# A change to a kernel

A Trainium2 kernel in raw Bass. Each change is traced through the code before it is run; then its result is given, and at the end why.

## The inputs

From the reference program:

~~~python
kernel_name = 'mk_seq_postln_d2_jaxref_r8_2ad373'
~~~

The reference program's inputs, by name, type and shape:

~~~text
L0_attn_x: float32 [1, 1024, 256]
L0_attn_Wq: float32 [16, 256, 16]
L0_attn_bq: float32 [16, 16]
L0_attn_Wk: float32 [16, 256, 16]
L0_attn_bk: float32 [16, 16]
L0_attn_Wv: float32 [16, 256, 16]
L0_attn_bv: float32 [16, 16]
L0_attn_Wo: float32 [256, 256]
L0_attn_bo: float32 [256]
L0_ffn_w_router: float32 [8, 256]
L0_ffn_wg: float32 [8, 128, 256]
L0_ffn_wu: float32 [8, 128, 256]
L0_ffn_wd: float32 [8, 256, 128]
L0_ffn_sw_gate: float32 [512, 256]
L0_ffn_sw_up: float32 [512, 256]
L0_ffn_sw_down: float32 [256, 512]
L0_ffn_gate_w: float32 [1, 256]
L1_attn_wq: float32 [256, 256]
L1_attn_wk: float32 [256, 256]
L1_attn_wv: float32 [256, 256]
L1_attn_wo: float32 [256, 256]
L1_ffn_Wg: float32 [256, 4]
L1_ffn_bg: float32 [4]
L1_ffn_W1: float32 [4, 256, 1024]
L1_ffn_W2: float32 [4, 1024, 256]
~~~

## The kernel

This version passes the check below. Parts that the changes do not touch are left out, as marked.

~~~python
from contextlib import ExitStack
import numpy as np
import concourse.bass as bass
from concourse import mybir
F32 = mybir.dt.float32
F32R = mybir.dt.float32r
BF16 = mybir.dt.bfloat16
ALU = mybir.AluOpType
ACT = mybir.ActivationFunctionType
AX = mybir.AxisListType
P = 128
T = 1024
D = 256
H = 16
HD = D // H
NT = T // P
KD = D // P
HALF = 512
# ... lines 19 to 27 left out
CAP = T // E1
MT1 = H1 // P
C_ID, C_CM, C_CMT, C_T8, C_T4, C_IOTA, C_SLOT, C_TRI, C_END = 0, 128, 256, 384, 448, 464, 720, 722, 850
ROWS = 3 * HD
SIDE = P // 2
# ... lines 33 to 39 stand in the diff
        self.nc, self.numbers = nc, []
    def __call__(self, name):
        sem = self.enter_context(self.nc.semaphore(name))
        self.numbers.append(sem.num)
        return sem
    def clear(self):
# ... lines 46 to 48 left out
        with self.nc.Block() as block:
            @block.sync
            def _(sp):
                for start, end in zip(starts, ends):
                    sp.sem_clear(range(start, end))
def product(pe, out, lhs, rhs, first, last):
    (lh, ll), (rh, rl) = lhs, rhs
    pe.matmul(out, lh, rl, start=first, stop=False, skip_group_check=True)
    pe.matmul(out, ll, rh, start=False, stop=False, skip_group_check=True)
    return pe.matmul(out, lh, rh, start=False, stop=last, skip_group_check=True)
def load_and_split(nc, mem, dram):
    with ExitStack() as ctx:
        sem = lambda name: mem["semaphore"](name)
# ... lines 62 to 65 left out
        x_high, w_high, low_done, preset = sem("x_high"), sem("w_high"), sem("low_done"), sem("preset")
        block = ctx.enter_context(nc.Block())
        @block.sync
        def _(sp):
            for k in range(KD):
                sp.dma_start(x_raw[:, k, :], dram["x_t"][:, k, :]).then_inc(x_in[k], 16)
            for n in range(2):
                sp.dma_start(w_raw[:, 2 * n:2 * n + 2, :], dram["w_attn"][:, 2 * n:2 * n + 2, :]).then_inc(w_in[n], 16)
            sp.dma_start(mem["consts"][:, :], dram["consts"]).then_inc(consts_in, 16)
            sp.dma_start(mem["bias_qk"][:, :], dram["bias_qk"]).then_inc(rest_in, 16)
            sp.dma_start(mem["bias_v"][:, :], dram["bias_v"].broadcast_to([P, D])).then_inc(rest_in, 16)
            sp.dma_start(mem["bias_o"][:, :], dram["bias_o"].broadcast_to([P, D])).then_inc(rest_in, 16)
            sp.dma_start(mem["bias_g"][:, :], dram["bias_g"].broadcast_to([P, E1])).then_inc(rest_in, 16)
            sp.wait_ge(rest_in, 16 * 4)
        @block.scalar
        def _(act):
            for k in range(KD):
                act.wait_ge(x_in[k], 16)
                act.activation(mem["xt_h"][:, k, :], x_raw[:, k, :], ACT.Copy).then_inc(x_high, 1)
            for n in range(2):
                w = slice(2 * n, 2 * n + 2)
                act.wait_ge(w_in[n], 16)
                act.activation(mem["wa_h"][:, w, :], w_raw[:, w, :], ACT.Copy).then_inc(w_high, 1)
        @block.gpsimd
        def _(pool):
            for side in range(2):
                rows = slice(side * SIDE + 32, (side + 1) * SIDE)
                pool.memset(mem["k_stack"][rows, :, :].bitcast(F32), 1.0).then_inc(preset, 1)
                pool.memset(mem["q_stack"][rows, :, :].bitcast(F32), 0.0).then_inc(preset, 1)
# ... lines 95 to 100 stand in the diff
                dve.wait_ge(x_high, k + 1)
                dve.tensor_tensor(mem["xt_l"][:, k, :], x_raw[:, k, :], mem["xt_h"][:, k, :].bitcast(F32),
                                  ALU.subtract).then_inc(low_done, 1)
            for n in range(2):
                w = slice(2 * n, 2 * n + 2)
# ... lines 106 to 112 stand in the diff
    causal, rope = layer == 0, layer == 1
# ... lines 114 to 120 stand in the diff
    def first_query(kt):
        return kt * P if causal else 0
    def query_tile(s):
        return NT - 1 - s % NT
    def keys_end(qt):
        return (qt + 1) * P if causal else T
# ... lines 127 to 130 left out
    with ExitStack() as ctx:
        sem = lambda name: mem["semaphore"](f"{name}_{layer}")
        sb = lambda name, shape, dt=F32: ctx.enter_context(nc.sbuf_tensor(f"{name}_{layer}", shape, dt))
        probs = sb("probs", [P, 4, T])
        part_rows = sb("part_rows", [P, 4, T], F32R)
# ... lines 136 to 146 stand in the diff
        written = [sem(f"written{m}") for m in range(2 * KD)]
        loaded = [sem(f"loaded{j}") for j in range(4)]
        max_loaded = [sem(f"max_loaded{j}") for j in range(4)]
# ... lines 150 to 158 stand in the diff
        def stack(name, h, rows):
            side, slot = h % 4 // 2, h % 2
# ... lines 161 to 166 stand in the diff
                t, m, _ = units[2 * g]
                rows, high, low = slice(m * P, (m + 1) * P), parts[:, g % 2, 0, :].bitcast(F32), parts[:, g % 2, 1, :].bitcast(F32)
                sp.wait_ge(low_ready, 2 * g + 2)
                sp.dma_start(scratch[t][rows, 0, :], high).then_inc(written[g], 16)
                sp.dma_start(scratch[t][rows, 1, :], high if t == "q" else low).then_inc(written[g], 16)
                sp.dma_start(scratch[t][rows, 2, :], low if t == "q" else high).then_inc(written[g], 16)
            def load_stacks(h):
                for name, t in (("q_stack", "q"), ("k_stack", "k")):
                    src = scratch[t][h * HD:(h + 1) * HD, :, :].rearrange("d l t -> (d l) t")
                    sp.dma_start(stack(name, h, slice(0, ROWS)).bitcast(F32), src).then_inc(loaded[h % 4], 16)
            def load_max(h):
                sp.wait_ge(max_ready, h + 1)
                for i in range(4):
                    dst = stack("q_stack", h, slice(TOP, SIDE)).bitcast(F32).rearrange("l (t i c) -> l t i c", i=4, c=32)[:, :, i, :]
                    sp.dma_start(dst, max_rows[32 * i:32 * i + 2 * NT, h % 2, :]).then_inc(max_loaded[h % 4], 16)
            if rope:
                sp.dma_start(tables, dram["rope"]).then_inc(extra_in, 16)
            else:
                sp.dma_start(mem["x"][:, :, :], dram["x_tok"]).then_inc(extra_in, 16)
            write_parts(0)
            write_parts(1)
            sp.wait_ge(written[0], 48)
            sp.wait_ge(written[1], 48)
            for h in range(4):
                load_stacks(h)
            write_parts(2)
            write_parts(3)
            load_max(0)
# ... lines 195 to 231 stand in the diff
                h, qt = s // NT, query_tile(s)
                parts_of = pieces(0, keys_end(qt))
                if n >= len(parts_of):
                    return
                a, b = parts_of[n]
                if n == 0:
                    if s % NT == 0:
                        pe.wait_ge(loaded[h % 4], 32 * (h // 4 + 1))
                    if s >= 2:
                        pe.wait_ge(scores_free, s - 1)
                mm = pe.matmul(scores_bank(s, a, b), stack("q_stack", h, slice(0, TOP))[:, qt * P:(qt + 1) * P],
                               stack("k_stack", h, slice(0, TOP))[:, a:b], start=True, stop=True)
                if n == len(parts_of) - 1:
                    mm.then_inc(scores_ready, 1)
            def transposed_scores(t, n):
                h, kt, at = t // NT, t % NT, st_number(t) + n
# ... lines 248 to 254 left out
                pe.matmul(bank(at % 3, 0, b - a), stack("k_stack", h, slice(0, SIDE))[:, kt * P:(kt + 1) * P],
                          stack("q_stack", h, slice(0, SIDE))[:, a:b], start=True, stop=True).then_inc(st_ready, 1)
            def times_v(t):
                h, kt = t // NT, t % NT
                first = kt if causal else 0
                if kt == 0 and h:
                    pe.wait_ge(sums_out, h)
                pe.wait_ge(exp_done, st_number(t + 1))
                if causal:
                    pe.wait_ge(masked, t + 1)
                for c in range(QUADS):
                    out = bank(7, h % 2 * (T // QUADS) + first * STRIP, (NT - first) * STRIP)
                    cols = probs[:, t % 4, :].rearrange("p (i c x) -> p c i x", c=QUADS, x=STRIP)[:, c, first:, :]
                    mm = pe.matmul(out[c * 2 * HD:(c + 1) * 2 * HD, :], v_ones[:, h, kt, :], cols,
# ... lines 269 to 289 stand in the diff
                    if t + 2 * NT < H * NT:
                        scores(t + 2 * NT, n)
# ... lines 292 to 299 stand in the diff
                g = u // 2
                act.wait_ge(unit_out, u + 1)
                if g >= 2 and n == 0:
# ... lines 303 to 313 stand in the diff
                    act.wait_ge(st_ready, at + 1)
                    act.activation(probs[:, t % 4, a:b], bank(at % 3, 0, b - a), ACT.Exp).then_inc(exp_done, 1)
            def take_sums(h):
# ... lines 317 to 322 stand in the diff
            act.wait_ge(written[3], 48)
            for t in range(H * NT):
# ... lines 325 to 331 stand in the diff
                g, n = u // 2, u % 2
                high, low = [parts[:, g % 2, l, n * HALF:(n + 1) * HALF] for l in range(2)]
                pool.wait_ge(high_ready, u + 1)
                pool.tensor_tensor(low, flat[:, u % 2, :], high.bitcast(F32), ALU.subtract).then_inc(low_ready, 1)
# ... lines 336 to 368 stand in the diff
                t, m, n = units[u]
# ... lines 370 to 376 stand in the diff
                    dve.tensor_scalar(dst, src, bias, scale, ALU.add, ALU.mult).then_inc(unit_out, 1)
                else:
                    cols = slice(n * HALF, (n + 1) * HALF)
                    if u == 0:
# ... lines 381 to 387 stand in the diff
                    dve.tensor_tensor(dst, dst, turned[:, u % 2, :], ALU.add).then_inc(unit_out, 1)
# ... lines 389 to 395 stand in the diff
                end = keys_end(qt)
                dve.wait_ge(scores_ready, s + 1)
                if causal:
                    dve.tensor_tensor_reduce(masked_scores[:, s % 2, 0:end], scores_bank(s, 0, end), mem["wide_mask"][:, T - end:T], 1.0, MASKED,
                                             ALU.add, ALU.max, row_max[:, h % 2, qt:qt + 1]).then_inc(scores_free, 1)
                else:
                    dve.tensor_reduce(row_max[:, h % 2, qt:qt + 1], scores_bank(s, 0, end), AX.X, ALU.max).then_inc(scores_free, 1)
            def finish_max(h):
                high, low = mem["max_parts"][:, 0:NT], mem["max_parts"][:, NT:2 * NT]
                dve.wait_ge(scores_free, (h + 1) * NT)
                dve.tensor_scalar(high, row_max[:, h % 2, :], -1.0, None, ALU.mult).then_inc(fin, 1)
                dve.wait_ge(fin, 2 * h + 1)
                dve.scalar_tensor_tensor(out=low, in0=row_max[:, h % 2, :], scalar=-1.0, in1=high.bitcast(F32),
                                         op0=ALU.mult, op1=ALU.subtract).then_inc(fin, 1)
                dve.wait_ge(fin, 2 * h + 2)
# ... lines 411 to 511 stand in the diff
    return borrowed(mem, 0, 2 * CW).rearrange("p (b c) -> p b c", b=2), borrowed(mem, 2 * CW, KD * NR0)
def experts_memory(mem):
    return borrowed(mem, 0, 2 * KD * H1).rearrange("p (b c) -> p b c", b=2), borrowed(mem, 2 * KD * H1, KD * E1)
class NormStage:
    def __init__(self, nc, ctx, mem, name, last=False):
        self.mem, self.last, self.count = mem, last, 0
        sb = lambda n, shape: ctx.enter_context(nc.sbuf_tensor(f"{n}_{name}", shape, F32))
        sem = lambda n: mem["semaphore"](f"{n}_{name}")
# ... lines 520 to 522 left out
        self.normed, self.turned, self.high, self.low = sem("normed"), sem("x_turned"), sem("xt_high"), sem("xt_low")
    def bank(self, n):
        return self.mem["ps"][:, (4 + n) * HALF:(5 + n) * HALF]
    def statistics(self, dve, t):
        self.count = norm_statistics(dve, self.stats, self.mv, self.mem["x"][:, t, :], t, self.step, self.count)
    def scalar(self, act):
        act.wait_ge(self.step, 2 * NT)
        act.activation(self.std[:, :], self.mv[:, :, 1], ACT.Sqrt, bias=self.mem["eps"][:, :]).then_inc(self.std_ready, 1)
        if not self.last:
            for n in range(4):
                k, g = n % 2, n // 2
                act.wait_ge(self.turned, n + 1)
                act.activation(self.mem["xt_h"][:, k, g * HALF:(g + 1) * HALF], self.bank(n), ACT.Copy).then_inc(self.high, 1)
    def tensor(self, pe):
        for n in range(4):
            k, g = n % 2, n // 2
            pe.wait_ge(self.normed, 4 * (g + 1))
            for t in range(4):
                mm = pe.transpose(self.bank(n)[:, t * P:(t + 1) * P], self.mem["x"][:, 4 * g + t, k * P:(k + 1) * P],
                                  self.mem["consts"][:, C_ID:C_ID + P])
            mm.then_inc(self.turned, 1)
    def vector(self, dve):
        x = self.mem["x"]
        dve.wait_ge(self.std_ready, 1)
        dve.reciprocal(self.rstd[:, :], self.std[:, :]).then_inc(self.rstd_ready, 1)
        dve.wait_ge(self.rstd_ready, 1)
        for t in range(NT):
            dve.tensor_scalar(x[:, t, :], x[:, t, :], self.mv[:, t, 0:1], self.rstd[:, t:t + 1],
                              ALU.subtract, ALU.mult).then_inc(self.normed, 1)
        if not self.last:
            for n in range(4):
                k, g = n % 2, n // 2
                dve.wait_ge(self.high, n + 1)
                xh = self.mem["xt_h"][:, k, g * HALF:(g + 1) * HALF]
                dve.tensor_tensor(self.mem["xt_l"][:, k, g * HALF:(g + 1) * HALF], self.bank(n), xh.bitcast(F32),
                                  ALU.subtract).then_inc(self.low, 1)
class Router:
    def __init__(self, nc, ctx, mem, name, columns, turned_bank, out, by_expert):
        self.mem, self.e, self.out, self.by_expert = mem, columns, out, by_expert
        self.rows = [mem["ps"][0:columns, (turned_bank + n) * HALF:(turned_bank + n + 1) * HALF] for n in range(2)]
        sb = lambda n, shape, dt=F32: ctx.enter_context(nc.sbuf_tensor(f"{n}_{name}", shape, dt))
        sem = lambda n: mem["semaphore"](f"{n}_{name}")
        self.high, self.low = sb("r_h", [P, KD * columns], F32R), sb("r_l", [P, KD * columns], F32R)
        self.high_ready, self.low_ready = sem("r_high"), sem("r_low")
        self.product_ready, self.product_out, self.logits_ready = sem("r_product"), sem("r_product_out"), sem("logits_ready")
    def products(self, pe):
        pe.wait_ge(self.low_ready, 1)
        for n in range(2):
            cols = slice(n * HALF, (n + 1) * HALF)
            for k in range(KD):
                r = slice(k * self.e, (k + 1) * self.e)
                mm = product(pe, self.rows[n], (self.high[:, r], self.low[:, r]),
                             (self.mem["xt_h"][:, k, cols], self.mem["xt_l"][:, k, cols]), k == 0, k == KD - 1)
            mm.then_inc(self.product_ready, 1)
    def turn(self, pe):
        for t in range(NT):
            if t % 4 == 0:
                pe.wait_ge(self.product_out, t // 4 + 1)
            mm = pe.transpose(self.out[:, t * self.e:(t + 1) * self.e], self.by_expert[:, t * P:(t + 1) * P],
                              self.mem["consts"][0:self.e, C_ID:C_ID + self.e])
        mm.then_inc(self.logits_ready, 1)
    def vector(self, dve, raw):
        dve.wait_ge(self.high_ready, 1)
        dve.tensor_tensor(self.low[:, :], raw, self.high[:, :].bitcast(F32), ALU.subtract).then_inc(self.low_ready, 1)
# ... lines 587 to 590 left out
class TopTwo:
    def __init__(self, nc, ctx, mem, name, experts, tri):
        self.mem, self.e, self.tri = mem, experts, tri
        sb = lambda n, shape: ctx.enter_context(nc.sbuf_tensor(f"{n}_{name}", shape, F32))
        sem = lambda n: mem["semaphore"](f"{n}_{name}")
# ... lines 596 to 602 left out
    def scalar(self, act):
        act.wait_ge(self.shift_ready, 1)
        act.activation(self.expd[:, :, :], self.shifted[:, :, :], ACT.Exp).then_inc(self.exp_ready, 1)
    def vector(self, dve):
        e, step = self.e, self.step
        flat = lambda a: a[:, :, :].rearrange("p t (e j) -> p t e j", j=e)
# ... lines 609 to 634 left out
def mixture_0(nc, mem, dram):
    ps, x, xt = mem["ps"], mem["x"], (mem["xt_h"], mem["xt_l"])
    with ExitStack() as ctx:
        sem = lambda name: mem["semaphore"](f"{name}_m0")
        sb = lambda name, shape, dt=F32: ctx.enter_context(nc.sbuf_tensor(f"{name}_m0", shape, dt))
        raw, r_raw = chunks_memory(mem)
# ... lines 641 to 656 left out
        norm = NormStage(nc, ctx, mem, "m0")
        block = ctx.enter_context(nc.Block())
        G, U = 0, 2
        def bank(b):
            return ps[:, b * HALF:(b + 1) * HALF]
# ... lines 662 to 664 left out
        def _(sp):
            sp.dma_start(w_next[:, :, :], dram["w_attn"][:, 4:10, :]).then_inc(next_in, 16)
            with sp.Fori(0, CH // 2 - 1) as i:
                for b in range(2):
                    sp.wait_ge(dn_low, i * 2 + (b + 1))
                    sp.dma_start(raw[:, b, :], dram["w_chunks0"][bass.ds(i * 2 + (b + 2), 1), :, :]
                                 .rearrange("c p n -> (c p) n")).then_inc(loaded[b], 16)
        @block.gpsimd
        def _(pool):
            def low(c, b, w, high, done):
                pool.wait_ge(high, c + 1)
                pool.tensor_tensor(w_l[:, b, w], raw[:, b, w], w_h[:, b, w].bitcast(F32), ALU.subtract).then_inc(done, 1)
            low(0, 0, UPW, up_high, up_low)
            with pool.Fori(0, CH // 2 - 1) as i:
                for b in range(2):
                    low(i * 2 + (b + 1), 1 - b, UPW, up_high, up_low)
                    low(i * 2 + b, b, DNW, dn_high, dn_low)
            low(CH - 1, 1, UPW, up_high, up_low)
            low(CH - 2, 0, DNW, dn_high, dn_low)
            low(CH - 1, 1, DNW, dn_high, dn_low)
            pool.wait_ge(next_high, 1)
            pool.tensor_tensor(mem["wa_l"][:, 4:10, :], w_next[:, :, :], mem["wa_h"][:, 4:10, :].bitcast(F32), ALU.subtract
                               ).then_inc(next_low, 1)
# ... lines 688 to 816 left out
def mixture_1(nc, mem, dram):
    ps, x, consts = mem["ps"], mem["x"], mem["consts"]
# ... lines 819 to 821 left out
    with ExitStack() as ctx:
        sem = lambda name: mem["semaphore"](f"{name}_m1")
        sb = lambda name, shape, dt=F32: ctx.enter_context(nc.sbuf_tensor(f"{name}_m1", shape, dt))
        raw, r_raw = experts_memory(mem)
# ... lines 826 to 833 left out
        before = sb("before", [P, NT, T], BF16)
# ... lines 835 to 847 left out
        preset, logits_out = sem("preset"), sem("logits_out")
# ... lines 849 to 857 left out
        back_ready, added, stored = sem("back_ready"), sem("added"), sem("stored")
        router = Router(nc, ctx, mem, "m1", E1, 2, ps[:, 0:NT * E1], score_row[0:E1, :])
        top = TopTwo(nc, ctx, mem, "m1", E1, C_T4)
        norm = NormStage(nc, ctx, mem, "m1", last=True)
        block = ctx.enter_context(nc.Block())
        def bank(b, a=0, n=HALF):
            return ps[:, b * HALF + a:b * HALF + a + n]
        LOGITS, ROW, DOWN, RANKS, XG, SMALL, UP = 0, 0, 1, 2, 4, 5, 6
        NQ = MT1 // 2
        @block.sync
        def _(sp):
            for e in range(1, E1):
                for n, done in ((0, w1_in), (1, w2_in)):
                    sp.wait_ge(w_low, 2 * (e - 1) + n + 1)
                    sp.dma_start(raw[:, n, :], dram["w_experts1"][e, n]).then_inc(done, 16)
            out = dram["out"].rearrange("(t p) d -> p t d", p=P)
            for t in range(0, NT, 2):
                sp.wait_ge(norm.normed, t + 2)
                sp.dma_start(out[:, t:t + 2, :], x[:, t:t + 2, :]).then_inc(stored, 16)
            sp.wait_ge(stored, 16 * (NT // 2))
        @block.gpsimd
        def _(pool):
            for e in range(E1):
                for n in range(2):
                    pool.wait_ge(w_high, 2 * e + n + 1)
                    at = 2 if n else e % 2
                    pool.tensor_tensor(w_l[:, at, :], raw[:, n, :], w_h[:, at, :].bitcast(F32), ALU.subtract
                                       ).then_inc(w_low, 1)
# ... lines 886 to 934 left out
        def _(pe):
# ... lines 936 to 983 left out
            for e in range(E1):
                pe.wait_ge(xgl_ready, e + 1)
                pe.wait_ge(w_low, 2 * e + 1)
                for q in range(NQ):
# ... lines 988 to 990 left out
                    for half in range(2):
                        for k in range(KD):
                            w = slice(k * H1 + (2 * q + half) * P, k * H1 + (2 * q + half + 1) * P)
                            mm = product(pe, bank(UP + q % 2, half * CAP, CAP), (w_h[:, e % 2, w], w_l[:, e % 2, w]),
# ... lines 995 to 1001 left out
                for s in range(ST):
                    for m in range(MT1):
# ... lines 1004 to 1006 left out
                        mm = product(pe, bank(DOWN, s * D, D), (g_h[:, g], g_l[:, g]),
# ... lines 1008 to 1011 left out
            for t in range(NT):
# ... lines 1013 to 1015 left out
                for e in range(E1):
                    for s in range(ST):
                        for y in y_parts:
                            mm = pe.matmul(bank(RANKS + t % 2, 0, D), one_hot_t[:, e, s, t * P:(t + 1) * P], y[:, e, s, :],
# ... lines 1020 to 1023 left out
        def _(dve):
# ... lines 1025 to 1049 left out
            def compare(e, a):
# ... lines 1051 to 1054 left out
                own, mine = slice(a * P, (a + 1) * P), score[:, a, e:e + 1]
# ... lines 1056 to 1098 left out
            for e in range(E1):
# ... lines 1100 to 1112 left out
                dve.tensor_tensor(scaled[:, :, :], bank(DOWN).rearrange("p (s d) -> p s d", s=ST),
                                  p_slot[:, e % 2, :].unsqueeze(2).broadcast_to([P, ST, D]), ALU.mult).then_inc(scaled_ready, 1)
                dve.wait_ge(yh_ready, e + 1)
                dve.tensor_tensor(y_parts[1][:, e, :, :], scaled[:, :, :], y_parts[0][:, e, :, :].bitcast(F32), ALU.subtract
# ... lines 1117 to 1119 left out
            for t in range(NT):
                dve.wait_ge(back_ready, t + 1)
                dve.tensor_tensor(x[:, t, :], bank(RANKS + t % 2, 0, D), x[:, t, :], ALU.add).then_inc(added, 1)
                dve.wait_ge(added, t + 1)
                norm.statistics(dve, t)
            norm.vector(dve)
def program(nc, dram):
# ... lines 1127 to 1132 stand in the diff
            return c.enter_context(nc.sbuf_tensor(name, shape, dt))
        mem = {
            "ps": ctx.enter_context(nc.psum_tensor("ps", [P, 8 * HALF], F32)),
            "x": sb(ctx, "x", [P, NT, D]),
            "xt_h": sb(ctx, "xt_h", [P, KD, T], F32R),
            "xt_l": sb(ctx, "xt_l", [P, KD, T], F32R),
            "y_sums": sb(ctx, "y_sums", [P, 3, KD, T]),
            "consts": sb(ctx, "consts", [P, C_END]),
            "eps": sb(ctx, "eps", [P, 1]),
            "bias_g": sb(ctx, "bias_g", [P, E1]),
        }
        with ExitStack() as heads:
            mem |= {
                "wide_mask": sb(heads, "wide_mask", [P, T]),
                "bias_qk": sb(heads, "bias_qk", [P, 4]),
                "bias_v": sb(heads, "bias_v", [P, D]),
                "bias_o": sb(heads, "bias_o", [P, D]),
                "wa_h": sb(heads, "wa_h", [P, 10, KD * D], F32R),
                "wa_l": sb(heads, "wa_l", [P, 10, KD * D], F32R),
                "q_stack": sb(heads, "q_stack", [P, 2, T], F32R),
                "k_stack": sb(heads, "k_stack", [P, 2, T], F32R),
                "v_ones": sb(heads, "v_ones", [P, H, NT, 2 * HD]),
                "row_max": sb(heads, "row_max", [P, 2, NT]),
                "max_parts": sb(heads, "max_parts", [P, 32], F32R),
            }
# ... lines 1158 to 1170 stand in the diff
    return w.reshape(k // P, P, n).transpose(1, 0, 2).reshape(P, -1)
def shape_constants():
    c = np.zeros((P, C_END), np.float32)
# ... lines 1174 to 1192 left out
def kernel(**inputs):
# ... lines 1194 to 1225 left out
    dram = {k: nc.dram_tensor(f"in_{k}", v.shape, F32, kind="ExternalInput").ap() for k, v in arrays.items()}
    dram["out"] = nc.dram_tensor("out", (T, D), F32, kind="ExternalOutput").ap()
# ... lines 1228 to 1230 left out
~~~

## The check

Each version is built for the chip and then run in the instruction-level simulator with its race detector on. The run must end, and the outputs must be finite and agree with the reference within bounds. A version can fail by a data race, a semaphore race, a deadlock, NaN or inf, wrong values, a read of memory that it has not written, or a refusal by the build. The simulator fills memory that was never written with NaN and refuses most reads of bytes that still belong to an earlier tile.

## Change 1, to the kernel above

~~~diff
--- before.py
+++ after.py
@@ -33,7 +33,7 @@
 TOP = SIDE - 2
 QUADS = P // (2 * HD)
 STRIP = P // QUADS
-WARM = (1, 3)
+GROUPS = ((0, H // 2), (H // 2, H - 2))
 class Semaphores(ExitStack):
     def __init__(self, nc):
         super().__init__()
@@ -95,6 +95,7 @@
         @block.vector
         def _(dve):
             dve.memset(mem["v_ones"][:, :, :, HD:2 * HD], 1.0).then_inc(preset, 1)
+            dve.memset(mem["wide_mask"][:, 0:T - P], 0.0).then_inc(preset, 1)
             dve.memset(mem["eps"][:, :], EPS).then_inc(preset, 1)
             dve.memset(mem["max_parts"][:, :].bitcast(F32), 0.0).then_inc(preset, 1)
             for k in range(KD):
@@ -106,7 +107,6 @@
                 dve.wait_ge(w_high, n + 1)
                 dve.tensor_tensor(mem["wa_l"][:, w, :], w_raw[:, w, :], mem["wa_h"][:, w, :].bitcast(F32),
                                   ALU.subtract).then_inc(low_done, 1)
-            dve.memset(mem["wide_mask"][:, 0:T - P], 0.0).then_inc(preset, 1)
             dve.wait_ge(consts_in, 16)
             dve.tensor_copy(mem["wide_mask"][:, T - P:T], mem["consts"][:, C_CM:C_CMT]).then_inc(low_done, 1)
 def attention(nc, mem, dram, layer):
@@ -114,7 +114,7 @@
     ps = mem["ps"]
     scratch = {"q": dram["q_parts"], "k": dram["k_parts"]}
     units = [(t, m, n) for m in range(KD) for t in "qk" for n in range(2)]
-    unit_bank, unit_after = (0, 2, 4, 6, 0, 2, 6, 0), (0, 0, 0, 0, 1, 2, 4, 5)
+    w_o = 9 if rope else 3
     w_at = {"q": 4, "qp": 5, "k": 6, "kp": 7, "v": 8} if rope else {"q": 0, "k": 1, "v": 2}
     def pieces(a, b):
         return [(c, min(c + HALF, b)) for c in range(a, b, HALF)]
@@ -136,11 +136,15 @@
         halves = lambda n: probs[:, n, :].rearrange("p (u c) -> p u c", u=2)
         flat, turned = halves(0), halves(1)
         parts = part_rows[:, :, :].rearrange("p (g l) t -> p g l t", l=2)
-        masked_scores = part_rows[:, 0:2, :].bitcast(F32)
+        masked_scores = mem["y_sums"][:, 1, :, :]
         tables = probs[:, 2:4, :]
+        yt_h, yt_l = part_rows[:, 0:2, :], part_rows[:, 2:4, :]
+        y_raw, normed, inverse = (mem["y_sums"][:, n, :, :] for n in range(3))
         v_ones, row_max = mem["v_ones"], mem["row_max"]
         max_rows = sb("max_rows", [P, 2, 32])
-        sums = sb("sums", [P, 2, T // QUADS])
+        sums, turned_sums, own = (sb(name, [P, 2, T // QUADS]) for name in ("sums", "turned_sums", "own"))
+        own_h, own_l = (sb(name, [P, 2, T // QUADS], F32R) for name in ("own_h", "own_l"))
+        shared_sums = sb("shared_sums", [P, H // KD * T // P])
         unit_ready, unit_out, high_ready, low_ready = sem("unit_ready"), sem("unit_out"), sem("high_ready"), sem("low_ready")
         rope_step = sem("rope_step")
         v_ready, v_out = sem("v_ready"), sem("v_out")
@@ -150,9 +154,15 @@
         scores_ready, scores_free, fin, max_ready = sem("scores_ready"), sem("scores_free"), sem("fin"), sem("max_ready")
         st_ready, exp_done, masked = sem("st_ready"), sem("exp_done"), sem("masked")
         pv_ready, sums_out, sums_written = sem("pv_ready"), sem("sums_out"), sem("sums_written")
-        stored = [sem("sums_stored0"), sem("sums_stored1")]
-        extra_in, recip_ready = sem("extra_in"), sem("sums_inverted")
-        biased = sem("x_biased")
+        rows_written, stored = sem("rows_written"), [sem("y_stored0"), sem("y_stored1")]
+        group_in, group_done = [sem("group0_in"), sem("group1_in")], sem("group_done")
+        group_out, inverse_in = [sem("group0_out"), sem("group1_out")], [sem("inverse0_in"), sem("inverse1_in")]
+        group_normed, group_high, group_low = sem("group_normed"), sem("group_high"), sem("group_low")
+        own_step, own_stored = sem("own_step"), sem("own_stored")
+        extra_in, biased = sem("extra_in"), sem("x_biased")
+        o_ready, o_out = sem("o_ready"), sem("o_out")
+        norm = NormStage(nc, ctx, mem, f"a{layer}")
+        mem["first_in"] = [sem("first0_in"), sem("first1_in"), sem("router_in")]
         block = ctx.enter_context(nc.Block())
         def bank(b, a=0, n=HALF):
             return ps[:, b * HALF + a:b * HALF + a + n]
@@ -161,6 +171,20 @@
             return mem[name][side * SIDE + rows.start:side * SIDE + rows.stop, slot, :]
         def scores_bank(s, a, b):
             return ps[:, (3 + 2 * (s % 2)) * HALF + a:(3 + 2 * (s % 2)) * HALF + b]
+        def store_heads(queue, h, transfers, signal, count):
+            rows = slice(h % 8 * HD, (h % 8 + 1) * HD)
+            for i in transfers:
+                c, (dst, src) = i % QUADS, ((yt_h, own_h), (yt_l, own_l))[i // QUADS]
+                queue.wait_ge(signal, count + i // QUADS)
+                queue.dma_start(by_tokens(dst[rows, 1, :].bitcast(F32))[:, c, :, :],
+                                src[c * 2 * HD:c * 2 * HD + HD, h % 2, :].bitcast(F32).rearrange("p (i x) -> p i x", x=STRIP)
+                                ).then_inc(own_stored, 16)
+        def out_bank(t):
+            return bank(3 + t // 2, t % 2 * D, D)
+        def by_strips(a):
+            return a.rearrange("p (c i x) -> p c i x", c=QUADS, x=STRIP)
+        def by_tokens(a):
+            return a.rearrange("p (i c x) -> p c i x", c=QUADS, x=STRIP)
         @block.sync
         def _(sp):
             def write_parts(g):
@@ -195,37 +219,67 @@
             load_max(1)
             sp.wait_ge(written[2], 48)
             sp.wait_ge(written[3], 48)
+            def group_flat(g):
+                heads = slice(GROUPS[g][0], GROUPS[g][1])
+                return dram["sum_rows"][heads].rearrange("h t -> (h t)").rearrange("(p x) -> p x", x=64)
+            def read_group(g):
+                sp.wait_ge(rows_written, 16 * GROUPS[g][1])
+                sp.dma_start(shared_sums[0:T * (GROUPS[g][1] - GROUPS[g][0]) // 64, :], group_flat(g)).then_inc(group_in[g], 16)
+            def write_group(g):
+                sp.wait_ge(group_done, g + 1)
+                sp.dma_start(group_flat(g), shared_sums[0:T * (GROUPS[g][1] - GROUPS[g][0]) // 64, :]).then_inc(group_out[g], 16)
+            def spread_group(g):
+                sp.wait_ge(group_out[g], 16)
+                for h in range(*GROUPS[g]):
+                    rows = slice(h % 8 * HD, (h % 8 + 1) * HD)
+                    sp.dma_start(inverse[rows, g, :], dram["sum_rows"][h:h + 1].broadcast_to([HD, T])).then_inc(inverse_in[g], 16)
             for h in range(H):
                 if h + 4 < H:
                     sp.wait_ge(st_ready, st_number((h + 1) * NT))
                     load_stacks(h + 4)
                 if h + 2 < H:
                     load_max(h + 2)
+                if h == 9:
+                    read_group(0)
+                if h == 11:
+                    write_group(0)
+                if h == 12:
+                    spread_group(0)
+            read_group(1)
+            write_group(1)
+            spread_group(1)
+            store_heads(sp, H - 2, range(2 * QUADS), own_step, 4)
+            store_heads(sp, H - 1, range(QUADS), own_step, 9)
             sp.wait_ge(extra_in, 16)
-            for k in range(KD):
-                sp.wait_ge(stored[k], 32 * H // KD)
+            sp.wait_ge(group_low, 2)
+            raw, r_raw = (chunks_memory if layer == 0 else experts_memory)(mem)
+            for n in range(2):
+                first = dram["w_chunks0"][n] if layer == 0 else dram["w_experts1"][0, n]
+                sp.dma_start(raw[:, n, :], first).then_inc(mem["first_in"][n], 16)
+                if n == 0:
+                    sp.dma_start(r_raw, dram[f"w_router{layer}"]).then_inc(mem["first_in"][2], 16)
         @block.tensor
         def _(pe):
             def unit(u):
                 t, m, n = units[u]
-                if unit_after[u]:
-                    pe.wait_ge(unit_out, unit_after[u])
+                if u >= 4:
+                    pe.wait_ge(unit_out, u - 3)
                 cols = slice(n * HALF, (n + 1) * HALF)
                 for r, name in enumerate([t, t + "p"][:1 + rope]):
                     for k in range(KD):
                         w = slice(k * D + m * P, k * D + (m + 1) * P)
-                        mm = product(pe, bank(unit_bank[u] + r),
+                        mm = product(pe, bank(2 * (u % 4) + r),
                                      (mem["wa_h"][:, w_at[name], w], mem["wa_l"][:, w_at[name], w]),
                                      (mem["xt_h"][:, k, cols], mem["xt_l"][:, k, cols]), k == 0, k == KD - 1)
                 mm.then_inc(unit_ready, 1)
             def project_v(t):
-                if t == 0:
-                    pe.wait_ge(unit_out, 3)
-                if t >= 2:
+                if t < 2:
+                    pe.wait_ge(unit_out, 5)
+                else:
                     pe.wait_ge(v_out, t - 1)
                 for k in range(KD):
                     toks, w = slice(t * P, (t + 1) * P), slice(k * D, (k + 1) * D)
-                    mm = product(pe, bank(4 + t % 2, 0, D), (mem["xt_h"][:, k, toks], mem["xt_l"][:, k, toks]),
+                    mm = product(pe, bank(t % 2, 0, D), (mem["xt_h"][:, k, toks], mem["xt_l"][:, k, toks]),
                                  (mem["wa_h"][:, w_at["v"], w], mem["wa_l"][:, w_at["v"], w]), k == 0, k == KD - 1)
                 mm.then_inc(v_ready, 1)
             def scores(s, n):
@@ -269,21 +323,20 @@
                                    start=kt == 0, stop=True, skip_group_check=True)
                 if kt == NT - 1:
                     mm.then_inc(pv_ready, 1)
-            def keep_warm():
-                pe.matmul(bank(7), mem["wa_h"][:, 0, 0:P], mem["xt_h"][:, 0, 0:HALF], start=True, stop=True)
-            for u in range(4):
+            def keep_warm(b, n):
+                pe.matmul(bank(b, 0, n), mem["wa_h"][:, 0, 0:P], mem["xt_h"][:, 0, 0:n], start=True, stop=True)
+            for u in range(8):
                 unit(u)
-            for t in range(NT):
-                project_v(t)
-            for u in range(4, 8):
-                unit(u)
-            pe.wait_ge(v_out, NT)
+            if not rope:
+                for t in range(NT):
+                    project_v(t)
             pe.wait_ge(unit_out, 8)
             for s in range(2 * NT):
                 scores(s, 0)
                 scores(s, 1)
-                for _ in range(WARM[layer]):
-                    keep_warm()
+                if rope and s % 2:
+                    project_v(s // 2)
+            pe.wait_ge(v_out, NT)
             for t in range(H * NT):
                 for n in range(2):
                     transposed_scores(t, n)
@@ -292,8 +345,27 @@
                 if t >= 3 and t % 2:
                     times_v(t - 3)
                     times_v(t - 2)
+                if causal and t + 2 * NT == H * NT:
+                    pe.wait_ge(scores_free, H * NT)
+                if causal and t + 2 * NT >= H * NT:
+                    keep_warm(3, D)
             times_v(H * NT - 2)
             times_v(H * NT - 1)
+            def project_out(t, k):
+                toks, w = slice(t * P, (t + 1) * P), slice(k * D, (k + 1) * D)
+                return product(pe, out_bank(t), (yt_h[:, k, toks], yt_l[:, k, toks]),
+                               (mem["wa_h"][:, w_o, w], mem["wa_l"][:, w_o, w]), k == 0 and t % 2 == 0, k == KD - 1)
+            pe.wait_ge(group_low, 1)
+            pe.wait_ge(scores_free, H * NT)
+            for t in range(NT):
+                project_out(t, 0)
+            for _ in range(6):
+                keep_warm(0, HALF)
+            pe.wait_ge(group_low, 2)
+            pe.wait_ge(own_stored, 2 * 16 * 2 * QUADS)
+            for t in range(NT):
+                project_out(t, 1).then_inc(o_ready, 1)
+            norm.tensor(pe)
         @block.scalar
         def _(act):
             for u, (t, m, n) in enumerate(units):
@@ -303,11 +375,11 @@
                     act.wait_ge(written[g - 2], 48)
                 act.activation(parts[:, g % 2, 0, n * HALF:(n + 1) * HALF], flat[:, u % 2, :], ACT.Copy
                                ).then_inc(high_ready, 1)
-                if rope and u == 3:
-                    for tile in range(NT):
-                        act.wait_ge(v_ready, tile + 1)
-                        act.activation(v_ones[:, :, tile, 0:HD], bank(4 + tile % 2, 0, D).rearrange("p (h d) -> p h d", d=HD),
-                                       ACT.Copy).then_inc(v_out, 1)
+            if rope:
+                for tile in range(NT):
+                    act.wait_ge(v_ready, tile + 1)
+                    act.activation(v_ones[:, :, tile, 0:HD], bank(tile % 2, 0, D).rearrange("p (h d) -> p h d", d=HD),
+                                   ACT.Copy).then_inc(v_out, 1)
             def exps(t):
                 for n, (a, b) in enumerate(st_pieces(t)):
                     at = st_number(t) + n
@@ -317,6 +389,7 @@
                 act.wait_ge(pv_ready, h + 1)
                 if h >= 2:
                     act.wait_ge(sums_written, 16 * (h - 1))
+                    act.wait_ge(rows_written, 16 * (h - 1))
                 act.activation(sums[:, h % 2, :], bank(7, h % 2 * (T // QUADS), T // QUADS), ACT.Copy).then_inc(sums_out, 1)
             act.wait_ge(low_ready, 8)
             act.wait_ge(written[2], 48)
@@ -325,7 +398,8 @@
                 exps(t)
                 if t % NT == 1 and t > NT:
                     take_sums(t // NT - 1)
-            take_sums(H - 1)
+            store_heads(act, H - 1, range(QUADS, 2 * QUADS), own_step, 9)
+            norm.scalar(act)
         @block.gpsimd
         def _(pool):
             def unit_low(u):
@@ -336,33 +410,32 @@
             def write_sums(h):
                 pool.wait_ge(sums_out, h + 1)
                 pool.dma_start(dram["head_sums"][h], sums[:, h % 2, :]).then_inc(sums_written, 16)
+                pool.dma_start(dram["sum_rows"][h].rearrange("(c x) -> c x", c=QUADS), sums[HD:P:2 * HD, h % 2, :]
+                               ).then_inc(rows_written, 16)
             def load_sums(h):
                 pool.wait_ge(sums_written, 16 * (h + 1))
                 src = dram["head_sums"][h].rearrange("(c n d) x -> n d c x", c=QUADS, d=HD)
-                for n in range(2):
-                    dst = mem["y_sums"][h % 8 * HD:(h % 8 + 1) * HD, 2 * n, h // 8, :].rearrange("p (c x) -> p c x", c=QUADS)
-                    pool.dma_start(dst, src[n]).then_inc(stored[h // 8], 16)
-            for u in range(4):
-                unit_low(u)
-            for u in range(4, 8):
-                pool.wait_ge(written[u // 2 - 2], 48)
-                unit_low(u)
+                dst = y_raw[h % 8 * HD:(h % 8 + 1) * HD, h // 8, :].rearrange("p (c x) -> p c x", c=QUADS)
+                pool.dma_start(dst, src[0]).then_inc(stored[h // 8], 16)
+            if rope:
+                for u in range(8):
+                    if u >= 4:
+                        pool.wait_ge(written[u // 2 - 2], 48)
+                    unit_low(u)
+            else:
+                pool.wait_ge(extra_in, 16)
+                for t in range(NT):
+                    pool.tensor_tensor(mem["x"][:, t, :], mem["x"][:, t, :], mem["bias_o"][:, :], ALU.add).then_inc(biased, 1)
             for t in range(H * NT):
                 h, kt = t // NT, t % NT
                 if causal:
                     pool.wait_ge(exp_done, st_number(t) + 1)
                     block_of = probs[:, t % 4, kt * P:(kt + 1) * P]
                     pool.affine_select(block_of, block_of, [[1, P]], ALU.is_ge, 0.0, base=0, channel_multiplier=-1).then_inc(masked, 1)
-                if h and kt == 3:
+                if h and kt == 3 and h < H - 1:
                     write_sums(h - 1)
-                if h and kt == 6:
+                if h and kt == 6 and h < H - 1:
                     load_sums(h - 1)
-            write_sums(H - 1)
-            load_sums(H - 1)
-            if layer == 0:
-                pool.wait_ge(extra_in, 16)
-                for t in range(NT):
-                    pool.tensor_tensor(mem["x"][:, t, :], mem["x"][:, t, :], mem["bias_o"][:, :], ALU.add).then_inc(biased, 1)
         @block.vector
         def _(dve):
             def unit_to_flat(u):
@@ -370,7 +443,7 @@
                 dve.wait_ge(unit_ready, u + 1)
                 if u >= 2:
                     dve.wait_ge(low_ready, u - 1)
-                src, dst = bank(unit_bank[u]), flat[:, u % 2, :]
+                src, dst = bank(2 * (u % 4)), flat[:, u % 2, :]
                 scale = HD ** -0.5 if t == "q" else 1.0
                 if not rope:
                     bias = mem["bias_qk"][:, 2 * (t == "k") + m:2 * (t == "k") + m + 1]
@@ -381,7 +454,7 @@
                         dve.wait_ge(extra_in, 16)
                     dve.scalar_tensor_tensor(out=dst, in0=src, scalar=scale, in1=tables[:, 0, cols],
                                              op0=ALU.mult, op1=ALU.mult).then_inc(rope_step, 1)
-                    dve.scalar_tensor_tensor(out=turned[:, u % 2, :], in0=bank(unit_bank[u] + 1), scalar=scale,
+                    dve.scalar_tensor_tensor(out=turned[:, u % 2, :], in0=bank(2 * (u % 4) + 1), scalar=scale,
                                              in1=tables[:, 1, cols], op0=ALU.mult, op1=ALU.mult
                                              ).then_inc(rope_step, 1)
                     dve.wait_ge(rope_step, 2 * u + 2)
@@ -389,7 +462,7 @@
             def v_to_sbuf(t):
                 dve.wait_ge(v_ready, t + 1)
                 heads = lambda a: a.rearrange("p (h d) -> p h d", d=HD)
-                dve.tensor_tensor(v_ones[:, :, t, 0:HD], heads(bank(4 + t % 2, 0, D)), heads(mem["bias_v"][:, :]), ALU.add
+                dve.tensor_tensor(v_ones[:, :, t, 0:HD], heads(bank(t % 2, 0, D)), heads(mem["bias_v"][:, :]), ALU.add
                                   ).then_inc(v_out, 1)
             def tile_max(s):
                 h, qt = s // NT, query_tile(s)
@@ -411,101 +484,73 @@
                 if h >= 2:
                     dve.wait_ge(max_loaded[(h - 2) % 4], 64 * ((h - 2) // 4 + 1))
                 dve.transpose(max_rows[:, h % 2, :], mem["max_parts"][:, :].bitcast(F32)).then_inc(max_ready, 1)
-            for u in range(4):
+            def unit_low(u):
+                g, n = u // 2, u % 2
+                high, low = [parts[:, g % 2, l, n * HALF:(n + 1) * HALF] for l in range(2)]
+                dve.wait_ge(high_ready, u + 1)
+                if g >= 2:
+                    dve.wait_ge(written[g - 2], 48)
+                dve.tensor_tensor(low, flat[:, u % 2, :], high.bitcast(F32), ALU.subtract).then_inc(low_ready, 1)
+            for u in range(8):
                 unit_to_flat(u)
+                if not rope and u:
+                    unit_low(u - 1)
             if not rope:
+                unit_low(7)
                 for t in range(NT):
                     v_to_sbuf(t)
-            for u in range(4, 8):
-                unit_to_flat(u)
-            if causal:
-                dve.wait_ge(written[2], 48)
-                dve.wait_ge(written[3], 48)
+            def invert_group(g):
+                rows = slice(0, T * (GROUPS[g][1] - GROUPS[g][0]) // 64)
+                dve.wait_ge(group_in[g], 16)
+                dve.reciprocal(shared_sums[rows, :], shared_sums[rows, :]).then_inc(group_done, 1)
             for h in range(H):
                 for s in range(h * NT, (h + 1) * NT):
                     tile_max(s)
                 finish_max(h)
-            dve.wait_ge(stored[0], 32 * H // KD)
-            dve.reciprocal(mem["y_sums"][:, 2, 0, :], mem["y_sums"][:, 2, 0, :]).then_inc(recip_ready, 1)
+                if h == 12:
+                    invert_group(0)
+            def group(g, rows):
+                dve.wait_ge(stored[g], 16 * (rows.stop // HD))
+                dve.wait_ge(inverse_in[g], 16 * (rows.stop // HD))
+                dve.tensor_tensor(by_tokens(normed[rows, g, :]), by_strips(y_raw[rows, g, :]), by_strips(inverse[rows, g, :]), ALU.mult
+                                  ).then_inc(group_normed, 1)
+                dve.wait_ge(group_normed, g + 1)
+                dve.tensor_copy(yt_h[rows, g, :], normed[rows, g, :]).then_inc(group_high, 1)
+                dve.wait_ge(group_high, g + 1)
+                dve.tensor_tensor(yt_l[rows, g, :], normed[rows, g, :], yt_h[rows, g, :].bitcast(F32), ALU.subtract
+                                  ).then_inc(group_low, 1)
+            def own_head(h, src):
+                n, count = h % 2, 5 * (h - (H - 2))
+                dve.stream_shuffle(turned_sums[:, n, :], src, [HD + i % HD for i in range(2 * HD)]).then_inc(own_step, 1)
+                dve.wait_ge(own_step, count + 1)
+                dve.reciprocal(turned_sums[:, n, :], turned_sums[:, n, :]).then_inc(own_step, 1)
+                dve.wait_ge(own_step, count + 2)
+                dve.tensor_tensor(own[:, n, :], src, turned_sums[:, n, :], ALU.mult).then_inc(own_step, 1)
+                dve.wait_ge(own_step, count + 3)
+                dve.tensor_copy(own_h[:, n, :], own[:, n, :]).then_inc(own_step, 1)
+                dve.wait_ge(own_step, count + 4)
+                dve.tensor_tensor(own_l[:, n, :], own[:, n, :], own_h[:, n, :].bitcast(F32), ALU.subtract).then_inc(own_step, 1)
+            group(0, slice(0, P))
+            invert_group(1)
+            dve.wait_ge(sums_out, H - 1)
+            own_head(H - 2, sums[:, (H - 2) % 2, :])
+            group(1, slice(0, P - 2 * HD))
+            dve.wait_ge(pv_ready, H)
+            own_head(H - 1, bank(7, (H - 1) % 2 * (T // QUADS), T // QUADS))
+            dve.wait_ge(extra_in, 16)
+            if not rope:
+                dve.wait_ge(biased, NT)
+            for t in range(NT):
+                dve.wait_ge(o_ready, t + 1)
+                dve.tensor_tensor(mem["x"][:, t, :], out_bank(t), mem["x"][:, t, :], ALU.add).then_inc(o_out, 1)
+                dve.wait_ge(o_out, t + 1)
+                norm.statistics(dve, t)
+            norm.vector(dve)
 def norm_statistics(dve, stats, mv, rows, t, step, count):
     dve.bn_stats(stats[:, t % 2, :], rows).then_inc(step, 1)
     dve.wait_ge(step, count + 1)
     dve.bn_aggr(mv[:, t, :], stats[:, t % 2, :]).then_inc(step, 1)
     return count + 2
-def output_projection(nc, mem, dram, layer):
-    ps, x = mem["ps"], mem["x"]
-    y_sums, exp_sums = mem["y_sums"][:, 0, :, :], mem["y_sums"][:, 2, :, :]
-    w_o = 3 if layer == 0 else 9
-    with ExitStack() as ctx:
-        sem = lambda name: mem["semaphore"](f"{name}_{layer}")
-        sb = lambda name, shape, dt=F32: ctx.enter_context(nc.sbuf_tensor(f"{name}_{layer}", shape, dt))
-        yt_h, yt_l = sb("yt_h", [P, KD, T], F32R), sb("yt_l", [P, KD, T], F32R)
-        recip_ready = sem("recip_ready")
-        y_ready, high_ready, low_ready = sem("y_ready"), sem("y_high"), sem("y_low")
-        normed = mem["y_sums"][:, 1, :, :]
-        o_ready, o_out = sem("o_ready"), sem("o_out")
-        norm = NormStage(nc, ctx, mem, f"a{layer}")
-        mem["first_in"] = [sem("first0_in"), sem("first1_in"), sem("router_in")]
-        block = ctx.enter_context(nc.Block())
-        @block.sync
-        def _(sp):
-            sp.wait_ge(low_ready, 4)
-            raw, r_raw = (chunks_memory if layer == 0 else experts_memory)(mem)
-            for n in range(2):
-                first = dram["w_chunks0"][n] if layer == 0 else dram["w_experts1"][0, n]
-                sp.dma_start(raw[:, n, :], first).then_inc(mem["first_in"][n], 16)
-                if n == 0:
-                    sp.dma_start(r_raw, dram[f"w_router{layer}"]).then_inc(mem["first_in"][2], 16)
-        def quarter(a, n):
-            k, g = n % 2, n // 2
-            return a[:, k, g * HALF:(g + 1) * HALF]
-        def strips(a, n):
-            k, g = n % 2, n // 2
-            return a[:, k, :].rearrange("p (c i x) -> p c i x", c=QUADS, x=STRIP)[:, :, 4 * g:4 * g + 4, :]
-        def in_strips(a, n):
-            return quarter(a, n).rearrange("p (i c x) -> p c i x", c=QUADS, x=STRIP)
-        def out_bank(t):
-            return ps[:, (2 + t % 2) * HALF:(2 + t % 2) * HALF + D]
-        @block.tensor
-        def _(pe):
-            for t in range(NT):
-                if t % 4 == 0:
-                    pe.wait_ge(low_ready, 2 + 2 * (t // 4))
-                if t >= 2:
-                    pe.wait_ge(o_out, t - 1)
-                toks = slice(t * P, (t + 1) * P)
-                for k in range(KD):
-                    w = slice(k * D, (k + 1) * D)
-                    mm = product(pe, out_bank(t), (yt_h[:, k, toks], yt_l[:, k, toks]),
-                                 (mem["wa_h"][:, w_o, w], mem["wa_l"][:, w_o, w]), k == 0, k == KD - 1)
-                mm.then_inc(o_ready, 1)
-            norm.tensor(pe)
-        @block.scalar
-        def _(act):
-            for n in range(4):
-                act.wait_ge(y_ready, n + 1)
-                act.activation(quarter(yt_h, n), quarter(normed, n), ACT.Copy).then_inc(high_ready, 1)
-            norm.scalar(act)
-        @block.gpsimd
-        def _(pool):
-            for n in range(4):
-                pool.wait_ge(high_ready, n + 1)
-                pool.tensor_tensor(quarter(yt_l, n), quarter(normed, n), quarter(yt_h, n).bitcast(F32), ALU.subtract
-                                   ).then_inc(low_ready, 1)
-        @block.vector
-        def _(dve):
-            for g in range(2):
-                dve.reciprocal(strips(exp_sums, 2 * g + 1), strips(exp_sums, 2 * g + 1)).then_inc(recip_ready, 1)
-                for n in (2 * g, 2 * g + 1):
-                    if n % 2:
-                        dve.wait_ge(recip_ready, g + 1)
-                    dve.tensor_tensor(in_strips(normed, n), strips(y_sums, n), strips(exp_sums, n), ALU.mult).then_inc(y_ready, 1)
-            for t in range(NT):
-                dve.wait_ge(o_ready, t + 1)
-                dve.tensor_tensor(x[:, t, :], out_bank(t), x[:, t, :], ALU.add).then_inc(o_out, 1)
-                dve.wait_ge(o_out, t + 1)
-                norm.statistics(dve, t)
-            norm.vector(dve)
 def borrowed(mem, start, width):
     return mem["y_sums"][:, :, :, :].rearrange("p n k t -> p (n k t)")[:, start:start + width]
 def chunks_memory(mem):
@@ -1127,6 +1172,7 @@
     dram = dict(dram)
     for t in "qk":
         dram[f"{t}_parts"] = nc.dram_tensor(f"{t}_parts", (D, 3, T), F32, kind="Internal").ap()
+    dram["sum_rows"] = nc.dram_tensor("sum_rows", (H, T), F32, kind="Internal").ap()
     dram["head_sums"] = nc.dram_tensor("head_sums", (H, P, T // QUADS), F32, kind="Internal").ap()
     with ExitStack() as ctx:
         def sb(c, name, shape, dt=F32):
@@ -1158,13 +1204,11 @@
             with Semaphores(nc) as mem["semaphore"]:
                 load_and_split(nc, mem, dram)
                 attention(nc, mem, dram, 0)
-                output_projection(nc, mem, dram, 0)
                 mixture_0(nc, mem, dram)
                 mem["semaphore"].clear()
             last = ctx.enter_context(Semaphores(nc))
             mem["semaphore"] = last
             attention(nc, mem, dram, 1)
-            output_projection(nc, mem, dram, 1)
         mixture_1(nc, mem, dram)
 def contraction_first(w):
     k, n = w.shape
~~~

### Trace

1. The diff, in order.
- `WARM` goes; `GROUPS = ((0, 8), (8, 14))`.
- The `wide_mask` memset moves earlier on the vector queue.
- Unit banks become `2 * (u % 4)`; `project_v` moves to banks 0 and 1.
- `masked_scores` moves to `y_sums` plane 1; `yt_h`/`yt_l` alias `part_rows`; `y_raw`, `normed`, `inverse` are `y_sums` planes 0, 1, 2.
- New: `turned_sums`, `own`, `own_h`, `own_l`, `shared_sums`, DRAM `sum_rows`, and semaphores for rows, groups and own heads.
- SP gains `read_group`, `write_group`, `spread_group`, `store_heads` and the first expert loads.
- PE gains `keep_warm(b, n)` and `project_out` into `out_bank(t)`, banks 3 to 6.
- ACT loses its last `take_sums` and gains half of head 15's stores. Pool writes rows and adds `bias_o` early. DVE gains lows, inversions, groups, own heads and the output addition.
- `output_projection` and its block are removed.

2. Units and V. Unit 4 reuses bank 0 after `unit_out` 1, unit 7 reuses bank 6 after 4. `project_v(0)` and `(1)` wait for `unit_out` 5, so unit 4 (banks 0, 1) has been read. Later V tiles wait `v_out, t - 1`. In layer 1 they run after `unit_out` 8, and `pe.wait_ge(v_out, NT)` precedes transposed scores in banks 0 to 2. These banks are closed.

3. Lows on DVE in layer 0. The order is unit 0, unit 1, low 0, unit 2. Unit 2 waits `low_ready` 1, which low 0 supplies. Low 4 waits `written[0]` 48, which follows `low_ready` 2. Unit 7 waits 6, given by low 5 after unit 6. No cycle.

4. Does the inversion inside the head loop hang? DVE at h = 12 waits `group_in[0]`. SP reads it at h = 9, after `load_max(11)`, which needs `max_ready` 12, already given by `finish_max(11)`. It also needs `rows_written` 128, the last of which is head 7, issued by Pool at h = 8, kt = 3. `load_max(13)` at SP's h = 11 needs `finish_max(13)`, after the inversion, but the read is already issued. At PE t = 112 `scores_free` 128 needs score 127, issued at t = 111. No cycle.

5. Counts. Group 0: 8 heads, 8*1024/64 = 128 rows of 64; group 1: 96 rows. Pool writes heads 0 to 13 (`h < H - 1`), so 14*16 = 224 matches `16 * GROUPS[1][1]`. `stored` and `inverse_in` reach 128 and 96. `own_step` reaches 5, then 10; the stores wait 4, 5, 9, 10. `own_stored`: 8 + 4 + 4 transfers, 256, equal to `2 * 16 * 2 * QUADS`.

6. Layout. Partition 32c + d holds y, 32c + 16 + d the sum. `sums[HD:P:2 * HD]` takes partitions 16, 48, 80, 112, giving four runs of 256 in (c, i, x) order. `by_strips` reads that order and `by_tokens` writes token i*128 + c*32 + x. The shuffle list takes 16 + i % 16 inside each 32. All agree.

7. `rows_written`: can increments of two heads mix? Pool's `load_sums` waits only `sums_written`, so rows DMA h-2 may still be in flight when rows DMA h-1 is issued, and in layer 1, where PE does not wait for `masked`, ACT's `rows_written, 16 * (h - 1)` can count either. The Trainium skill's DMA page warns of exactly this with two DMAs sharing a semaphore. `read_group(0)` at 128 has the same exposure to head 8's write. This is a real weakness on paper. Both transfers come from one Pool queue a head apart, so whether the detector objects depends on how it orders that queue.

8. Reuse of `y_sums`. `masked_scores` writes precede `finish_max(15)`'s `scores_free` 128 wait on DVE, before `group(0)` writes `normed`. SP's expert loads wait `group_low` 2, after the last read of all three planes. `yt` overwrites `part_rows` after `stored[0]`, which descends from ACT, which waited `written[2]` and `written[3]`. Closed.

9. `keep_warm(3, D)` runs after `scores_free` 128; `keep_warm(0, HALF)` after `times_v(127)` waited every `exp_done`. DVE's read of bank 7 for head 15 follows `pv_ready` 16, and PE writes that bank again only in `norm.tensor`, behind `normed`.

10. Accumulation in `out_bank`. Tiles 0 and 1 share bank 3: columns 0:256 and 256:512. Only tile 0 starts with `k == 0 and t % 2 == 0`, clearing the bank's bits; tile 1's first product overwrites, later ones add. By the skill's PSUM page, values come out right if nothing collides.

11. Who reads these banks, and when? PE runs `project_out(t, 1).then_inc(o_ready, 1)` for t = 0 to 7 with no wait inside the loop. DVE runs `dve.wait_ge(o_ready, t + 1)` then reads `out_bank(t)`. At t = 0, `o_ready` 1 releases DVE to read bank 3, columns 0:256, on all 128 partitions. PE's next three matmuls are `project_out(1, 1)`, writing bank 3, columns 256:512, on the same 128 partitions. No semaphore orders the two. The same pair recurs at t = 2/3 (bank 4), 4/5 (bank 5), 6/7 (bank 6).

12. Does something hold DVE back? Its earlier waits, among them `pv_ready`, `extra_in` and `biased`, are all met before. PE meanwhile waits `own_stored` 256, a DMA round trip after DVE's last own-head step, so DVE stands at the `o_ready` wait when PE starts. Overlap is expected in practice too. The removed code alternated banks `2 + t % 2` with `pe.wait_ge(o_out, t - 1)`; both protections have gone. The Trainium skill's PSUM page says a TensorE write against a VectorE read in one bank and quadrant collides even at disjoint columns, without arbitration. The bytes differ, but the bank does not.

13. Remaining places. `store_heads` writes `yt` rows 96:128 of plane 1, disjoint from `group(1)`'s 0:96. Space grows by about 8 KiB in the attention scope, where the visible tensors total near 172 KiB of about 208.

14. Weighing. The certain fault is the shared output bank: PE writes tile t + 1 while DVE reads tile t, unordered on every schedule. The mixed `rows_written` count comes earlier in the run but depends on whether two DMAs of one queue are taken as ordered. The forecast is a PSUM bank conflict in layer 0's output projection, with a semaphore race as the alternative.

Verdict before the run: it fails with a data race (chance of passing: 17 in 100).

### Result

The version failed with a semaphore race.

~~~text
SemaphoreRace: SP (I-232) waits for semaphore $139 rows_written_0 >= 128, which can be met by Pool (I-2696) (incremented it to 128) and also by Pool (I-2717) (incremented it to 144): on hardware the wait may pass after either.
~~~

## Trying a fix

Step 7 names it: head 8's Pool DMA (144) is unordered with head 7's (128), for SP's `read_group(0)` and, in layer 1, likewise for ACT. Pool's wait before each rows DMA orders both. The conflict of step 11 remains, so DVE also waits for both tiles of a bank.

~~~diff
--- before.py
+++ after.py
@@ -411,4 +411,6 @@
                 pool.wait_ge(sums_out, h + 1)
                 pool.dma_start(dram["head_sums"][h], sums[:, h % 2, :]).then_inc(sums_written, 16)
+                if h:
+                    pool.wait_ge(rows_written, 16 * h)
                 pool.dma_start(dram["sum_rows"][h].rearrange("(c x) -> c x", c=QUADS), sums[HD:P:2 * HD, h % 2, :]
                                ).then_inc(rows_written, 16)
@@ -542,5 +544,5 @@
                 dve.wait_ge(biased, NT)
             for t in range(NT):
-                dve.wait_ge(o_ready, t + 1)
+                dve.wait_ge(o_ready, t // 2 * 2 + 2)
                 dve.tensor_tensor(mem["x"][:, t, :], out_bank(t), mem["x"][:, t, :], ALU.add).then_inc(o_out, 1)
                 dve.wait_ge(o_out, t + 1)
~~~

Each rows increment now follows all earlier ones, so 144 comes after the increments that 128 counts; ACT's waits gain the same order. Pool waits only for its own issued DMA, so no cycle forms. The output wait reaches at most 8, which PE supplies without waiting for DVE. No space is added. The main risk is a later fault in the new group or own-head path that the first message hid. Chance of passing: 77 in 100.

The patched version passed the check.

The run confirms that the check accepts the kernel with both hunks; the patched version was not run on a chip. The `rows_written` wait cures the race and gives up the overlap of two heads' row transfers. It stands before every rows DMA except head 0's, not "before each rows DMA". The `o_ready` hunk gives up overlap inside a bank, and no run tested it alone.

## Why change 1 failed

The Trainium skill's DMA page decides it: engine increments from a later DMA can fill a count before an earlier one has fully landed, and one queue does not order their writes. A chip could thus read stale `sum_rows` of head 7 (not run). Before the change `write_sums` issued only the `head_sums` transfer, and `load_sums` waited for its full count before the next head's.

The trace in hindsight. Step 7 reached the cause but left it hanging: "whether the detector objects depends on how it orders that queue". The DMA page settles this: one queue does not order a later DMA after an earlier one's writes, and only the full completion count shows that those have landed. Following `sums_out` 9 back to `take_sums(8)`, which waits only for `rows_written` 112, confirms step 7's point that heads 7 and 8 can be in flight together.

Step 14 then called the `project_out` bank conflict "certain" and forecast a data race from it, though it granted that the `rows_written` count comes earlier in the run. That race is just as independent of schedule, and the run failed with it.

Steps 11 and 12 look sound: `dve.wait_ge(o_ready, t + 1)` lets DVE read one half of a bank while PE writes the other. No run of the failing version shows that fault. The patched version does not have it: `t // 2 * 2 + 2` waits for both tiles of the bank, consistent with the PSUM page's rule.

To carry over. When the DMAs of successive loop trips raise one semaphore, check for each wait that every increment it does not count is ordered after the wait or after the increments it counts. A wait on that semaphore in the issuing queue before the next trip's DMA is one way; a wait on only the semaphore of a companion DMA issued ahead of the DMA in question, as `head_sums` is here, or a shared queue, does not give that order.
